# A change to a kernel

A Trainium2 kernel in Tile for eight cores. Each change is traced through the code before it is run; then its result is given, and at the end why.

## The inputs

From the reference program:

~~~python
kernel_name = 'mk_metaformer_d1_conv_nchw512_c7bd1d'
~~~

The reference program's inputs, by name, type and shape, before any split over the cores:

~~~text
x: bfloat16 [8, 512, 32, 32]
L0_conv_Wq: bfloat16 [512, 512]
L0_conv_bq: bfloat16 [512]
L0_conv_Wk: bfloat16 [512, 512]
L0_conv_bk: bfloat16 [512]
L0_conv_Wv: bfloat16 [512, 512]
L0_conv_bv: bfloat16 [512]
L0_conv_Wo: bfloat16 [512, 512]
L0_conv_bo: bfloat16 [512]
L0_ffn_Wa: bfloat16 [3, 160, 160]
L0_ffn_ba: bfloat16 [3, 160]
L0_ffn_Ws: bfloat16 [3, 160, 160]
L0_ffn_bs: bfloat16 [3, 160]
~~~

## The kernel

This version passes the check below.

~~~python
from concourse import mybir
from concourse.kernels.custom_comms.operand import get_peer_info
from concourse.masks import make_identity
F32 = mybir.dt.float32
BF = mybir.dt.bfloat16
FP16 = mybir.dt.float16
I32 = mybir.dt.int32
AF = mybir.ActivationFunctionType
ALU = mybir.AluOpType
AX = mybir.AxisListType
ENG = mybir.EngineType
MAGIC = 12582912.0
CORES = ("core_a", "core_b", "hbm")
CT_ORDER = [0, 2, 3, 1]
def input_shard_spec():
    return {"x": (CORES, None, None, None)}
def chip_cores(arm):
    by_rank = {}
    k = int(arm) - int(arm) % 8
    for p in range(8):
        other = type(arm)(k + p, n=512)
        by_rank[other.logical % 8] = other.pa
    return by_rank
def kernel(tc, ins, outs):
    nc = tc.nc
    with (
        tc.sbuf_pool(name="keep", bufs=1) as keep,
        tc.sbuf_pool(name="work", bufs=2) as work,
        tc.psum_pool(name="ps_s", bufs=2) as ps_s,
        tc.psum_pool(name="ps_o", bufs=2) as ps_o,
        tc.psum_pool(name="ps_m", bufs=2) as ps_m,
    ):
        every = [keep.tile([128, 7, 4, 512], BF, name=f"every{p}") for p in range(2)]
        early_cm = tc.sbuf_pool(name="early", bufs=1)
        with tc.collective(
            replica_groups=[list(range(8))], shared_outs=[e[:] for e in every], sems=6
        ) as cc:
            with tc.manual_schedule(engines={ENG.PE}):
                _body(tc, nc, ins, outs, keep, work, ps_s, ps_o, ps_m, every, cc, early_cm)
def _body(tc, nc, ins, outs, keep, work, ps_s, ps_o, ps_m, every, cc, early_cm):
    early = early_cm.__enter__()
    nc.scalar.preload_act_table_set("natural_log_exp_and_others")
    x = keep.tile([128, 4, 1024], BF, name="x")
    xd = ins["x"][0].rearrange("(t p) h w -> p t (h w)", p=128)
    for t in range(4):
        nc.sync.dma_start(out=x[:, t, :], in_=xd[:, t, :])
    wnat = {}
    for n in ("Wq", "Wk", "Wv", "Wo"):
        wnat[n] = (keep if n == 'Wo' else early).tile([128, 4, 512], BF, name=f"nat{n}")
        nc.sync.dma_start(out=wnat[n][:], in_=ins["L0_conv_" + n][:, :].rearrange("(t p) c -> p t c", p=128))
    bq = keep.tile([128, 4], BF, name="bq")
    nc.gpsimd.dma_start(out=bq[:], in_=ins["L0_conv_bq"].rearrange("(t p) -> p t", p=128))
    brow = keep.tile([1, 2, 512], BF, name="brow")
    nc.gpsimd.dma_start(out=brow[:, 0, :], in_=ins["L0_conv_bv"].rearrange("(o c) -> o c", o=1))
    nc.gpsimd.dma_start(out=brow[:, 1, :], in_=ins["L0_conv_bo"].rearrange("(o c) -> o c", o=1))
    ident = keep.tile([128, 128], BF, name="ident")
    make_identity(nc, ident[:])
    mean_w = keep.tile([128, 128], BF, name="mean_w")
    nc.vector.memset(mean_w[:], 1.0 / 512)
    est_w = keep.tile([128, 128], BF, name="est_w")
    nc.vector.memset(est_w[:], 1.0 / 256)
    ones1 = keep.tile([1, 128], BF, name="ones1")
    nc.vector.memset(ones1[:], 1.0)
    eps6 = keep.tile([128, 1], F32, name="eps6")
    nc.vector.memset(eps6[:], 1e-6)
    eps5 = keep.tile([128, 1], F32, name="eps5")
    nc.vector.memset(eps5[:], 1e-5)
    warm = ps_m.tile([128, 512], F32, name="warm", tag="m")
    warm_src = early.tile([128, 512], BF, name="warm_src")
    nc.vector.memset(warm_src[:], 0.0)
    for i in range(6):
        nc.tensor.matmul(warm[:], lhsT=warm_src[:, 0:128], rhs=warm_src[:], start=True, stop=True)
    xsq = early.tile([128, 4, 1024], BF, name="xsq")
    for t in range(4):
        nc.vector.tensor_tensor(out=xsq[:, t, :], in0=x[:, t, :], in1=x[:, t, :], op=ALU.mult)
    xn = keep.tile([128, 4, 1024], FP16, name="xn")
    m_ps = ps_s.tile([128, 2, 512], F32, name="m_ps", tag="s")
    s_ps = ps_s.tile([128, 2, 512], F32, name="s_ps", tag="s")
    for t in range(4):
        for dst, src in ((m_ps, x), (s_ps, xsq)):
            for n in range(2):
                nc.tensor.matmul(dst[:, n, :], lhsT=mean_w[:], rhs=src[:, t, 512 * n:512 * n + 512], start=t == 0, stop=t == 3)
    def normalize_x(n):
        msq = early.tile([128, 512], F32, name="msq", bufs=2)
        nc.scalar.activation(msq[:], m_ps[:, n, :], AF.Square)
        var = early.tile([128, 512], F32, name="var", bufs=2)
        nc.vector.tensor_tensor(out=var[:], in0=s_ps[:, n, :], in1=msq[:], op=ALU.subtract)
        lnv = early.tile([128, 512], F32, name="lnv", bufs=2)
        nc.scalar.activation(lnv[:], var[:], AF.Ln, bias=eps6[:])
        rstd = early.tile([128, 512], F32, name="rstd", bufs=2)
        nc.scalar.activation(rstd[:], lnv[:], AF.Exp, scale=-0.5)
        mr = early.tile([128, 512], FP16, name="mr", bufs=2)
        nc.vector.tensor_tensor(out=mr[:], in0=m_ps[:, n, :], in1=rstd[:], op=ALU.mult)
        for t in range(4):
            xr = early.tile([128, 512], FP16, name="xr", bufs=4)
            nc.vector.tensor_tensor(out=xr[:], in0=x[:, t, 512 * n:512 * n + 512], in1=rstd[:], op=ALU.mult)
            nc.vector.tensor_tensor(out=xn[:, t, 512 * n:512 * n + 512], in0=xr[:], in1=mr[:], op=ALU.subtract)
    wT = {n: keep.tile([128, 4, 512], BF, name=f"t{n}") for n in ("Wq", "Wk", "Wv", "Wo")}
    def transpose_w(n, ct, on_act):
        p = ps_m.tile([128, 4, 128], BF, name="p", tag="m")
        for ot in range(4):
            nc.tensor.transpose(p[:, ot, :], wnat[n][:, ot, 128 * ct:128 * ct + 128], ident[:])
        dst = wT[n][:, ct, :].rearrange("p (a b) -> p a b", a=4)
        if on_act:
            nc.scalar.activation(dst, p[:], AF.Copy)
        else:
            nc.vector.tensor_copy(dst, p[:])
    bv_rep = keep.tile([128, 512], F32, name="bv_rep")
    bo_rep = keep.tile([128, 512], F32, name="bo_rep")
    xb = keep.tile([128, 4, 1024], BF, name="xb")
    def bias_rows(i):
        p = ps_m.tile([128, 512], F32, name="p", tag="m")
        nc.tensor.matmul(p[:], lhsT=ones1[:], rhs=brow[:, i, :], start=True, stop=True)
        nc.scalar.activation((bv_rep, bo_rep)[i][:], p[:], AF.Copy)
        if i == 1:
            for t in range(4):
                for n in range(2):
                    nc.gpsimd.tensor_tensor(out=xb[:, t, 512 * n:512 * n + 512], in0=x[:, t, 512 * n:512 * n + 512],
                                            in1=bo_rep[:], op=ALU.add)
    qT = [keep.tile([128, 1024], FP16, name=f"qT{h}") for h in range(4)]
    kT = [keep.tile([128, 1024], FP16, name=f"kT{h}") for h in range(4)]
    v = keep.tile([128, 8, 8, 65], BF, name="v")
    nc.gpsimd.memset(v[:, :, :, 64:65], 1.0)
    def project_q(hp, n, on_act=False):
        p = ps_m.tile([128, 512], F32, name="p", tag="m")
        for t in range(4):
            nc.tensor.matmul(p[:], lhsT=wT["Wq"][:, t, 128 * hp:128 * hp + 128], rhs=xn[:, t, 512 * n:512 * n + 512],
                             start=t == 0, stop=t == 3)
        src = p[:].rearrange("p (cl par j jp) -> p par cl j jp", par=2, j=4, jp=2)
        dst = qT[hp][:].rearrange("p (par jp cl j) -> p par cl j jp", par=2, jp=2, j=4)
        for par in range(2):
            d, c = dst[:, par, 32 * n:32 * n + 32], src[:, par]
            if on_act:
                nc.scalar.activation(d, c, AF.Identity, bias=bq[:, hp:hp + 1])
            else:
                nc.vector.tensor_scalar(d, c, bq[:, hp:hp + 1], None, op0=ALU.add)
    def project_k(hp, n, on_act=False):
        p = ps_m.tile([128, 512], F32, name="p", tag="m")
        for t in range(4):
            nc.tensor.matmul(p[:], lhsT=wT["Wk"][:, t, 128 * hp:128 * hp + 128], rhs=xn[:, t, 512 * n:512 * n + 512],
                             start=t == 0, stop=t == 3)
        if on_act:
            nc.scalar.activation(kT[hp][:, 512 * n:512 * n + 512], p[:], AF.Copy)
        else:
            nc.vector.tensor_copy(kT[hp][:, 512 * n:512 * n + 512], p[:])
    def project_v(kt):
        p = ps_m.tile([128, 512], F32, name="p", tag="m")
        for t in range(4):
            nc.tensor.matmul(p[:], lhsT=xn[:, t, 128 * kt:128 * kt + 128], rhs=wT["Wv"][:, t, :], start=t == 0, stop=t == 3)
        nc.vector.tensor_tensor(out=v[:, kt, :, 0:64], in0=p[:].rearrange("p (h d) -> p h d", h=8),
                                in1=bv_rep[:].rearrange("p (h d) -> p h d", h=8), op=ALU.add)
    shift = [keep.tile([128, 1], F32, name=f"shift{h}") for h in range(4)]
    rm = [keep.tile([128, 2], BF, name=f"rm{h}") for h in range(4)]
    def estimate_a(hp):
        for h in range(2):
            p = ps_m.tile([128, 128], F32, name="p", tag="m")
            nc.tensor.matmul(p[:], lhsT=qT[hp][64 * h:64 * h + 64, 0:1024:8], rhs=kT[hp][64 * h:64 * h + 64, 0:1024:8],
                             start=True, stop=True)
            nc.vector.tensor_reduce(rm[hp][:, h:h + 1], p[:], axis=AX.X, op=ALU.max)
    def estimate_b(hp):
        p2 = ps_m.tile([128, 2], F32, name="p2", tag="m")
        nc.tensor.matmul(p2[:], lhsT=est_w[:], rhs=rm[hp][:], start=True, stop=True)
        neg = work.tile([128, 1], F32, name="neg")
        nc.vector.tensor_reduce(neg[:], p2[:], axis=AX.X, op=ALU.add)
        nc.vector.tensor_scalar(shift[hp][:], neg[:], -1.35 * 0.125, None, op0=ALU.mult)
    oT = [[keep.tile([128, 2, 64, 4], BF, name=f"oT{par}{hp}") for hp in range(4)] for par in range(2)]
    rc_all = keep.tile([128, 8, 8], F32, name="rc_all")
    on_of = {}
    def normalize(par, hp, h, o):
        if h == 0:
            on_of[par, hp] = work.tile([128, 2, 2, 2, 64], BF, name="on")
        on = on_of[par, hp]
        ov = o[:, 0:260].rearrange("p (t e) -> p t e", e=65)
        rc = rc_all[:, 4 * par + hp, 4 * h:4 * h + 4]
        nc.vector.reciprocal(rc, ov[:, :, 64])
        nc.vector.tensor_tensor(
            out=on[:, h].rearrange("p c j d -> p j c d"),
            in0=ov[:, :, 0:64].rearrange("p (j c) d -> p j c d", j=2),
            in1=rc.rearrange("p (j c) -> p j c", j=2).unsqueeze(3).to_broadcast([128, 2, 2, 64]),
            op=ALU.mult)
    def transpose_o(par, hp):
        on = on_of[par, hp]
        p = ps_m.tile([128, 4, 128], BF, name="p", tag="m")
        for h in range(2):
            for c in range(2):
                nc.tensor.transpose(p[:, 2 * h + c, :], on[:, h, c].rearrange("p j d -> p (j d)"), ident[:])
        nc.vector.tensor_copy(oT[par][hp][:].rearrange("p h c j -> p (h c j)"), p[:].rearrange("p a b -> p (a b)"))
    def scores(par, hp, kt):
        s = ps_s.tile([128, 2, 512], F32, name="s", tag="s")
        for h in range(2):
            nc.tensor.matmul(s[:, h, :], lhsT=kT[hp][64 * h:64 * h + 64, 128 * kt:128 * kt + 128],
                             rhs=qT[hp][64 * h:64 * h + 64, 512 * par:512 * par + 512], start=True, stop=True)
        pt = work.tile([128, 2, 512], BF, name="pt", bufs=4)
        nc.scalar.activation(pt[:], s[:], AF.Exp, bias=shift[hp][:], scale=0.125)
        return pt
    def values(o, hp, h, kt, pt):
        for t in range(4):
            nc.tensor.matmul(o[:, 65 * t:65 * t + 65], lhsT=pt[:, h, 128 * t:128 * t + 128],
                             rhs=v[:, kt, 2 * hp + h, :], start=kt == 0 and t == 0, stop=kt == 7 and t == 3,
                             skip_group_check=True)
    def attention(groups, fillers):
        pts = {}
        o = {}
        for i in range(len(groups) + 1):
            if i < len(groups):
                par, hp, kt = groups[i]
                pts[i] = [scores(par, hp, kt), scores(par, hp, kt + 1)]
            fill = list(fillers.get(i, ()))
            half = len(fill) // 2 if i < len(groups) else 0
            for f in fill[:half]:
                f()
            if i > 0:
                par, hp, kt = groups[i - 1]
                for h in range(2):
                    if kt == 0:
                        o[h] = ps_o.tile([128, 512], F32, name="o", tag="o")
                    for d in range(2):
                        values(o[h], hp, h, kt + d, pts[i - 1][d])
                    if kt == 6:
                        normalize(par, hp, h, o[h])
            for f in fill[half:]:
                f()
    nat1 = keep.tile([128, 3, 128], BF, name="nat1")
    nat2 = keep.tile([128, 3, 384], BF, name="nat2")
    nat3 = keep.tile([4, 384], BF, name="nat3")
    w1T = keep.tile([128, 3, 128], BF, name="w1T")
    w2T = keep.tile([128, 3, 3, 128], BF, name="w2T")
    w3T = keep.tile([128, 3, 4], BF, name="w3T")
    for tl in (nat1, nat2, nat3):
        nc.gpsimd.memset(tl[:], 0.0)
    for i, (wn, bn) in enumerate((("Wa", "ba"), ("Ws", "bs"))):
        w, b = ins["L0_ffn_" + wn], ins["L0_ffn_" + bn]
        col = lambda l, lo, hi: b[l, lo:hi].rearrange("(p o) -> p o", o=1)
        r = 256 + 32 * i
        q = nc.sync
        q.dma_start(out=nat1[:, i, 0:37], in_=w[0, 0:128, 0:37])
        q.dma_start(out=nat1[:, i, 37:38], in_=col(0, 0, 128))
        q.dma_start(out=nat1[32 * i:32 * i + 32, 2, 0:37], in_=w[0, 128:160, 0:37])
        q.dma_start(out=nat1[32 * i:32 * i + 32, 2, 37:38], in_=col(0, 128, 160))
        q.dma_start(out=nat2[:, i, 128 * i:128 * i + 128], in_=w[1, 0:128, 0:128])
        q.dma_start(out=nat2[:, i, r:r + 32], in_=w[1, 0:128, 128:160])
        q.dma_start(out=nat2[:, i, 320:321], in_=col(1, 0, 128))
        q.dma_start(out=nat2[32 * i:32 * i + 32, 2, 128 * i:128 * i + 128], in_=w[1, 128:160, 0:128])
        q.dma_start(out=nat2[32 * i:32 * i + 32, 2, r:r + 32], in_=w[1, 128:160, 128:160])
        q.dma_start(out=nat2[32 * i:32 * i + 32, 2, 320:321], in_=col(1, 128, 160))
        q.dma_start(out=nat3[2 * i:2 * i + 2, 128 * i:128 * i + 128], in_=w[2, 100:102, 0:128])
        q.dma_start(out=nat3[2 * i:2 * i + 2, r:r + 32], in_=w[2, 100:102, 128:160])
        q.dma_start(out=nat3[2 * i:2 * i + 2, 320:321], in_=col(2, 100, 102))
    nc.gpsimd.memset(nat1[64:65, 2, 37:38], 1.0)
    nc.gpsimd.memset(nat2[64:65, 2, 320:321], 1.0)
    for i in range(3):
        nc.gpsimd.tensor_copy(nat1[:, i, 64:102], nat1[:, i, 0:38])
    def ffn_weights(u):
        p = ps_m.tile([128, 3, 128], BF, name="p", tag="m")
        if u == 0:
            for i in range(3):
                nc.tensor.transpose(p[:, i, :], nat1[:, i, :], ident[:])
            nc.vector.tensor_copy(w1T[:], p[:])
        elif u < 4:
            for ot in range(3):
                nc.tensor.transpose(p[:, ot, :], nat2[:, ot, 128 * (u - 1):128 * u], ident[:])
            nc.vector.tensor_copy(w2T[:, u - 1], p[:])
        else:
            for i in range(3):
                nc.tensor.transpose(p[:, i, 0:4], nat3[:, 128 * i:128 * i + 128], ident[0:4, 0:4])
            nc.vector.tensor_copy(w3T[:], p[:, :, 0:4])
    fsel = keep.tile([128, 8], BF, name="fsel")
    xsel = keep.tile([128, 2], BF, name="xsel")
    nc.vector.tensor_copy(xsel[:], ident[:, 105:107])
    nc.vector.memset(fsel[:, 7:8], 0.0)
    nc.vector.tensor_copy(fsel[:, 4:7], ident[:, 0:3])
    pw = keep.tile([128, 16], BF, name="pw")
    iota = keep.tile([128, 16], F32, name="iota")
    for i in range(16):
        nc.gpsimd.memset(pw[:, i:i + 1], 2.0 ** -i)
        nc.gpsimd.memset(iota[:, i:i + 1], MAGIC + i)
    fprod = keep.tile([128, 4, 16], F32, name="fprod")
    fsum = keep.tile([128, 4], F32, name="fsum")
    nc.vector.tensor_tensor(out=fprod[:], in0=ident[:, 16:80].rearrange("p (g i) -> p g i", g=4),
                            in1=pw[:].unsqueeze(1).to_broadcast([128, 4, 16]), op=ALU.mult)
    nc.vector.tensor_reduce(fsum[:], fprod[:], axis=AX.X, op=ALU.add)
    nc.vector.tensor_copy(fsel[:, 0:4].rearrange("p (s b) -> p s b", s=2), fsum[:].rearrange("p (b s) -> p s b", b=2))
    def project_out(par, hp):
        p = ps_m.tile([128, 512], F32, name="p", tag="m")
        for j in range(4):
            nc.tensor.matmul(p[:], lhsT=oT[par][hp][:, :, :, j].rearrange("p h c -> p (h c)"), rhs=wT["Wo"][:, j, :],
                             start=j == 0, stop=j == 3)
        nc.vector.tensor_tensor(out=tt[par][:, hp, :], in0=p[:], in1=xb[:, hp, 512 * par:512 * par + 512], op=ALU.add)
        eng = nc.vector if par == 1 and hp == 3 else nc.gpsimd
        eng.tensor_tensor(out=tsq[par][:, hp, :], in0=tt[par][:, hp, :], in1=tt[par][:, hp, :], op=ALU.mult)
    st = {}
    def psum(par, shape, dt, name):
        if par == 1:
            return ps_s.tile(shape, dt, name=name, tag="s")
        return ps_m.tile(shape, dt, name=name, tag="m")
    def stats_tiles(par):
        if par == 1:
            both = ps_s.tile([128, 2, 512], F32, name="both", tag="s")
            st["pm", par], st["pq", par] = both[:, 0, :], both[:, 1, :]
        else:
            st["pm", par] = ps_m.tile([128, 512], F32, name="pm", tag="m")[:]
            st["pq", par] = ps_m.tile([128, 512], F32, name="pq", tag="m")[:]
    def stats(par, which, hps):
        src = tt[par] if which == "pm" else tsq[par]
        for hp in hps:
            nc.tensor.matmul(st[which, par], lhsT=mean_w[:], rhs=src[:, hp, :], start=hp == 0, stop=hp == 3, skip_group_check=True)
    def token_norm(par):
        pm, pq = st["pm", par], st["pq", par]
        rs = late.tile([128, 512], F32, name="rs2")
        nc.scalar.activation(rs[:], pm, AF.Square)
        nc.vector.tensor_tensor(out=rs[:], in0=pq, in1=rs[:], op=ALU.subtract)
        nc.scalar.activation(rs[:], rs[:], AF.Ln, bias=eps5[:])
        nc.scalar.activation(rs[:], rs[:], AF.Exp, scale=-0.5)
        r1 = late.tile([128, 512], FP16, name="r1")
        nc.scalar.activation(r1[:], rs[:], AF.Copy, bias=1.0)
        mr = late.tile([128, 512], FP16, name="mr2")
        nc.vector.tensor_tensor(out=mr[:], in0=pm, in1=rs[:], op=ALU.mult)
        st["rs"], st["r1"], st["mr"] = rs, r1, mr
    def features(par):
        rs, mr = st["rs"], st["mr"]
        t_ = tt[par]
        xr = late.tile([128, 512], FP16, name="xr2")
        nc.vector.tensor_tensor(out=xr[:], in0=t_[:, 0, :], in1=rs[:], op=ALU.mult)
        xl = late.tile([128, 512], FP16, name="xl")
        nc.vector.tensor_tensor(out=xl[:], in0=xr[:], in1=mr[:], op=ALU.subtract)
        bits = late.tile([128, 512], BF, name="bits")
        nc.vector.tensor_scalar(bits[:], xl[:], 0.5, None, op0=ALU.is_gt)
        st["xl"], st["bits"] = xl, bits
        feat = late.tile([128, 4, 128], BF, name="feat")
        nc.gpsimd.memset(feat[:], 0.0)
        nc.gpsimd.memset(feat[:, :, 37:38], 1.0)
        nc.gpsimd.memset(feat[:, :, 101:102], 1.0)
        st["feat"] = feat
    def results(par):
        r1, mr = st["r1"], st["mr"]
        t_ = tt[par]
        nc.vector.tensor_tensor(out=fin[par][:, 0, :], in0=t_[:, 0, :], in1=st["xl"][:], op=ALU.add)
        for slot, ct in list(enumerate(CT_ORDER))[1:]:
            c2 = late.tile([128, 512], BF, name="c2", bufs=2)
            nc.vector.tensor_tensor(out=c2[:], in0=t_[:, ct, :], in1=r1[:], op=ALU.mult)
            nc.vector.tensor_tensor(out=fin[par][:, slot, :], in0=c2[:], in1=mr[:], op=ALU.subtract)
    def hidden(par):
        feat, bits, xl = st["feat"], st["bits"], st["xl"]
        pf = psum(par, [128, 4, 16], F32, "pf")
        for k in range(4):
            nc.tensor.matmul(pf[:, k, 0:8], lhsT=bits[:, 128 * k:128 * k + 128], rhs=fsel[:], start=k == 0, stop=False,
                             skip_group_check=True)
            nc.tensor.matmul(pf[:, k, 8:10], lhsT=xl[:, 128 * k:128 * k + 128], rhs=xsel[:], start=False, stop=k == 3,
                             skip_group_check=True)
        ex = late.tile([128, 4, 4], I32, name="ex")
        nc.vector.tensor_scalar(ex[:], pf[:, :, 0:4].bitcast(I32), 23, None, op0=ALU.logical_shift_right)
        nib = late.tile([128, 4, 4], F32, name="nib")
        nc.vector.tensor_scalar(nib[:], ex[:], -1.0, 127.0, op0=ALU.mult, op1=ALU.add)
        some = late.tile([128, 4, 4], F32, name="some")
        nc.vector.tensor_scalar(some[:], nib[:], 100.0, None, op0=ALU.is_lt)
        fv = feat[:].rearrange("p k (s c) -> p k s c", s=2)
        nc.vector.tensor_tensor(out=fv[:, :, :, 0:2], in0=nib[:].rearrange("p k (s b) -> p k s b", s=2),
                                in1=some[:].rearrange("p k (s b) -> p k s b", s=2), op=ALU.mult)
        nc.vector.tensor_copy(fv[:, :, :, 35:37], pf[:, :, 8:10].unsqueeze(2).to_broadcast([128, 4, 2, 2]))
        yield
        pT = psum(par, [128, 4, 128], BF, "pT")
        for k in range(4):
            nc.tensor.transpose(pT[:, k, :], feat[:, k, :], ident[:])
        fT = late.tile([128, 512], BF, name="fT")
        nc.vector.tensor_copy(fT[:].rearrange("p (a b) -> p a b", a=4), pT[:])
        f = late.tile([128, 4, 3], F32, name="f")
        nc.vector.tensor_copy(f[:], pf[:, :, 4:7])
        msk = late.tile([128, 4, 2], F32, name="msk")
        tmp = late.tile([128, 4], F32, name="tmp")
        nc.vector.tensor_tensor(out=msk[:, :, 0], in0=f[:, :, 0], in1=f[:, :, 1], op=ALU.mult)
        nc.vector.tensor_tensor(out=tmp[:], in0=f[:, :, 0], in1=msk[:, :, 0], op=ALU.subtract)
        nc.vector.tensor_tensor(out=msk[:, :, 1], in0=tmp[:], in1=f[:, :, 2], op=ALU.mult)
        act1 = late.tile([128, 4], F32, name="act1")
        nc.vector.tensor_tensor(out=act1[:], in0=msk[:, :, 0], in1=msk[:, :, 1], op=ALU.add)
        act2 = late.tile([128, 4], F32, name="act2")
        nc.vector.tensor_scalar(act2[:], act1[:], 2.0, None, op0=ALU.mult)
        yield
        h1 = late.tile([128, 3, 2, 512], BF, name="h1")
        h2 = late.tile([128, 3, 2, 512], BF, name="h2")
        def relu(dst, src, k):
            if k % 2 == 0:
                nc.scalar.activation(dst, src, AF.Relu)
            else:
                nc.vector.tensor_scalar(dst, src, 0.0, None, op0=ALU.max)
        def hid_psum():
            if par == 1:
                two = ps_s.tile([128, 2, 512], F32, name="two", tag="s")
                return [two[:, 0, :], two[:, 1, :]]
            return [ps_m.tile([128, 512], F32, name="ph", tag="m")[:] for _ in range(2)]
        for o in range(3):
            ph = hid_psum()
            for s in range(2):
                nc.tensor.matmul(ph[s], lhsT=w1T[64 * s:64 * s + 64, o, :], rhs=fT[64 * s:64 * s + 64, :], start=True, stop=True)
            for s in range(2):
                relu(h1[:, o, s, :], ph[s], s)
            yield
        for o in range(3):
            dts = [(0, 2), (1, 2), (0, 1, 2)][o]
            ph = hid_psum()
            for s in range(2):
                for d in dts:
                    nc.tensor.matmul(ph[s], lhsT=w2T[:, d, o, :], rhs=h1[:, d, s, :], start=d == dts[0], stop=d == dts[-1])
                relu(h2[:, o, s, :], ph[s], s)
                yield
        py = psum(par, [128, 4, 2, 4], F32, "py")
        for k in range(4):
            for s in range(2):
                for d in range(3):
                    nc.tensor.matmul(py[:, k, s, :], lhsT=h2[:, d, s, 128 * k:128 * k + 128], rhs=w3T[:, d, :],
                                     start=k == 0 and s == 0 and d == 0, stop=k == 3 and s == 1 and d == 2, skip_group_check=True)
        ya = late.tile([128, 2, 4, 2, 2], F32, name="ya")
        for n in range(2):
            nc.vector.tensor_tensor(out=ya[:, n], in0=py[:, :, :, 2 * n:2 * n + 2],
                                    in1=msk[:, :, n].unsqueeze(2).unsqueeze(3).to_broadcast([128, 4, 2, 2]), op=ALU.mult)
        y = late.tile([128, 4, 2, 2], F32, name="y")
        nc.vector.tensor_tensor(out=y[:], in0=ya[:, 0], in1=ya[:, 1], op=ALU.add)
        rr = late.tile([128, 4, 2], F32, name="rr")
        nc.vector.tensor_scalar(rr[:], y[:, :, :, 0], 0.0, 15.0, op0=ALU.max, op1=ALU.min)
        rm_ = late.tile([128, 4, 2], F32, name="rm_")
        nc.vector.tensor_scalar(rm_[:], rr[:], MAGIC, None, op0=ALU.add)
        oh = late.tile([128, 4, 33], BF, name="oh")
        eq = late.tile([128, 4, 2, 16], F32, name="eq")
        nc.vector.tensor_tensor(out=eq[:], in0=rm_[:].unsqueeze(3).to_broadcast([128, 4, 2, 16]),
                                in1=iota[:].unsqueeze(1).unsqueeze(1).to_broadcast([128, 4, 2, 16]), op=ALU.is_equal)
        nc.vector.tensor_tensor(out=oh[:, :, 0:32], in0=eq[:].rearrange("p k s i -> p k (s i)"),
                                in1=act2[:].unsqueeze(2).to_broadcast([128, 4, 32]), op=ALU.mult)
        nc.vector.scalar_tensor_tensor(out=oh[:, :, 32], in0=y[:, :, 1, 1], scalar=0.5, in1=act1[:], op0=ALU.is_gt, op1=ALU.mult)
        yield
        pO = psum(par, [33, 4, 128], BF, "pO")
        for k in range(4):
            nc.tensor.transpose(pO[:, k, :], oh[:, k, :], ident[:])
        f1 = fin[par][0:33, 3, :]
        nc.vector.tensor_tensor(out=f1, in0=pO[:].rearrange("p a b -> p (a b)"), in1=f1, op=ALU.add)
    out_d = outs[0].rearrange("b (t p) h w -> b p t (h w)", p=128)
    PIECES = [[(0, 2, 0, 128)], [(2, 3, 0, 128), (3, 4, 64, 128)], [(3, 4, 0, 64)]]
    def send(par, parts):
        for arm in tc.SwitchCoreId([ENG.Pool, ENG.SP]):
            r = arm.logical % 8
            cores = chip_cores(arm)
            if r == 0 and par == 0 and 0 in parts:
                cc.wait_entry_barrier(synchronizes=[e[:] for e in every])
            for part in parts:
                sem = cc.sems[3 * par + part]
                if r != 0:
                    info = get_peer_info(arm.pa, cores[0])
                    for lo, hi, p0, p1 in PIECES[part]:
                        cc.remote_dma(every[par][p0:p1, r - 1, lo:hi, :], fin[par][p0:p1, lo:hi, :], remote_sem=sem,
                                      pid=info.peer_pid, routing_id=info.peer_routing_id, dma_engine_mask=info.peer_dma_mask)
                    continue
                n_sem = sum(bin(get_peer_info(cores[q], arm.pa).peer_dma_mask).count("1") for q in range(1, 8))
                cc.wait_inc(sem, n_sem * len(PIECES[part]), acquire=[every[par][p0:p1, :, lo:hi, :] for lo, hi, p0, p1 in PIECES[part]])
                for b in range(8):
                    for lo, hi, p0, p1 in PIECES[part]:
                        src = fin[par][p0:p1, lo:hi, :] if b == 0 else every[par][p0:p1, b - 1, lo:hi, :]
                        cts = CT_ORDER[lo:hi]
                        step = cts[1] - cts[0] if len(cts) > 1 else 1
                        nc.sync.dma_start(out=out_d[b][p0:p1, cts[0]:cts[-1] + 1:step, 512 * par:512 * par + 512], in_=src)
    def later(f, *args):
        return lambda: f(*args)
    def hidden_of(par):
        yield from hidden(par)
    normalize_x(0)
    for ct in range(4):
        transpose_w("Wq", ct, True)
    for ct in range(4):
        transpose_w("Wk", ct, True)
    project_q(0, 0, True)
    project_k(0, 0, True)
    normalize_x(1)
    for ct in range(4):
        transpose_w("Wv", ct, True)
    bias_rows(0)
    project_v(0)
    project_v(1)
    project_q(0, 1, True)
    project_k(0, 1, True)
    early_cm.__exit__(None, None, None)
    late_cm = tc.sbuf_pool(name="late", bufs=1, reuse_waits="tile")
    late = late_cm.__enter__()
    tt = [late.tile([128, 4, 512], BF, name=f"t{par}") for par in range(2)]
    tsq = [late.tile([128, 4, 512], BF, name=f"tsq{par}") for par in range(2)]
    fin = [late.tile([128, 4, 512], BF, name=f"fin{par}") for par in range(2)]
    estimate_a(0)
    estimate_b(0)
    groups = [(par, hp, kt) for par in range(2) for hp in range(4) for kt in range(0, 8, 2)]
    fillers = {i: [] for i in range(len(groups) + 1)}
    for i in range(3):
        fillers[i] += [later(project_v, 2 + 2 * i), later(project_v, 3 + 2 * i)]
    for hp in range(1, 4):
        g = 4 * hp - 4
        units = [later(project_q, hp, 0), later(project_k, hp, 0), later(project_q, hp, 1), later(project_k, hp, 1),
                 later(estimate_a, hp), later(estimate_b, hp)]
        at = [1, 2, 3, 3, 3, 3] if hp == 1 else [0, 1, 2, 2, 3, 3]
        for u, d in zip(units, at):
            fillers[g + d].append(u)
    def add(i, *f):
        fillers[i].append(later(*f))
    hid0 = hidden_of(0)
    step0 = lambda: next(hid0, None)
    add(4, bias_rows, 1)
    for j in range(4):
        add(12 + j, transpose_w, "Wo", j, False)
    for u in range(5):
        add(13 + u // 2, ffn_weights, u)
    for par in range(2):
        for hp in range(4):
            g = 16 * par + 4 * hp + 5
            if g <= len(groups):
                fillers[g].insert(0, later(transpose_o, par, hp))
    for j in range(4):
        add(18 + j // 2, project_out, 0, j)
    add(20, stats_tiles, 0)
    add(20, stats, 0, "pm", range(4))
    add(20, stats, 0, "pq", range(4))
    add(20, token_norm, 0)
    add(21, features, 0)
    add(21, results, 0)
    add(21, send, 0, (0, 1))
    add(21, project_out, 1, 0)
    for g in (23, 24, 25, 25, 26, 26, 27, 27, 28, 28, 29, 30, 31):
        add(g, step0)
    add(25, project_out, 1, 1)
    add(30, project_out, 1, 2)
    add(31, send, 0, (2,))
    add(32, stats_tiles, 1)
    add(32, stats, 1, "pm", range(3))
    add(32, stats, 1, "pq", range(3))
    attention(groups, fillers)
    transpose_o(1, 3)
    project_out(1, 3)
    stats(1, "pm", (3,))
    stats(1, "pq", (3,))
    token_norm(1)
    features(1)
    results(1)
    for _ in hidden(1):
        pass
    send(1, (0, 1, 2))
    late_cm.__exit__(None, None, None)
~~~

## The check

Each version is built for the chip and then run in the instruction-level simulator with its race detector on. The run must end, and the outputs must be finite and agree with the reference within bounds. A version can fail by a data race, a semaphore race, a deadlock, NaN or inf, wrong values, a read of memory that it has not written, or a refusal by the build. The simulator fills memory that was never written with NaN and refuses most reads of bytes that still belong to an earlier tile. Tile gives a tile its slot at its first write; tiles of one tag take their slots in the order in which the code first writes them, while other ready work may be reordered; a deadlock over slots is found when the kernel is built. The race detector takes semaphore waits and drains, with what follows from them, as order. Queue order serves between TensorE's matmuls and transposes, except in the row-tile case below; on another engine it does not order a compute instruction's write after an earlier compute instruction's read, whatever the distance. It also counts as data races, when nothing orders them, two engines on one PSUM bank and 32-partition quadrant, reads included; two matmuls from different row tiles of one tiling mode into one bank and quadrant; and two Pool instructions in which different Q7 cores both read or both write the same 16 partitions, the cores being counted from each operand's start partition. A wait on an engine's compute instruction covers its earlier compute instructions. Most reads of SBUF or PSUM bytes last written under another tensor's name are refused, padding included.

## Change 1, to the kernel above

~~~diff
--- before.py
+++ after.py
@@ -10,6 +10,7 @@
 AX = mybir.AxisListType
 ENG = mybir.EngineType
 MAGIC = 12582912.0
+RC_LO, RC_HI = 1e-25, 1e28
 CORES = ("core_a", "core_b", "hbm")
 CT_ORDER = [0, 2, 3, 1]
 def input_shard_spec():
@@ -61,6 +62,8 @@
     nc.vector.memset(est_w[:], 1.0 / 256)
     ones1 = keep.tile([1, 128], BF, name="ones1")
     nc.vector.memset(ones1[:], 1.0)
+    ones_p = keep.tile([128, 1], BF, name="ones_p")
+    nc.vector.memset(ones_p[:], 1.0)
     eps6 = keep.tile([128, 1], F32, name="eps6")
     nc.vector.memset(eps6[:], 1e-6)
     eps5 = keep.tile([128, 1], F32, name="eps5")
@@ -198,10 +201,12 @@
             nc.tensor.matmul(o[:, 65 * t:65 * t + 65], lhsT=pt[:, h, 128 * t:128 * t + 128],
                              rhs=v[:, kt, 2 * hp + h, :], start=kt == 0 and t == 0, stop=kt == 7 and t == 3,
                              skip_group_check=True)
-    def attention(groups, fillers):
+    def attention(groups, fillers, before):
         pts = {}
         o = {}
         for i in range(len(groups) + 1):
+            for f in before.get(i, ()):
+                f()
             if i < len(groups):
                 par, hp, kt = groups[i]
                 pts[i] = [scores(par, hp, kt), scores(par, hp, kt + 1)]
@@ -220,6 +225,45 @@
                         normalize(par, hp, h, o[h])
             for f in fill[half:]:
                 f()
+    flag = [keep.tile([1, 1], I32, name=f"flag{par}") for par in range(2)]
+    def check_sums(par):
+        rcs = rc_all[:, 4 * par:4 * par + 4, :]
+        inside = work.tile([128, 4, 8], F32, name="inside")
+        nc.vector.tensor_scalar(inside[:], rcs, RC_LO, RC_HI, op0=ALU.max, op1=ALU.min)
+        nc.vector.tensor_tensor(out=inside[:], in0=inside[:], in1=rcs, op=ALU.is_equal)
+        low = work.tile([128, 1], BF, name="low")
+        nc.vector.tensor_reduce(low[:], inside[:].rearrange("p a b -> p (a b)"), axis=AX.X, op=ALU.min)
+        n_ok = ps_m.tile([1, 1], F32, name="n_ok", tag="m")
+        nc.tensor.matmul(n_ok[:], lhsT=low[:], rhs=ones_p[:], start=True, stop=True)
+        nc.vector.tensor_scalar(flag[par][:], n_ok[:], 127.5, None, op0=ALU.is_lt)
+    def attention_by_row_max(par, scratch):
+        pr, ptx = scratch[:, 0:2, :], scratch[:, 2:4, :].rearrange("p a (b c) -> p (a b) c", c=128)
+        for hp in range(4):
+            on = work.tile([128, 2, 2, 2, 64], BF, name="on")
+            on_of[par, hp] = on
+            for h in range(2):
+                rows = slice(64 * h, 64 * h + 64)
+                for qt in range(4):
+                    q0 = 512 * par + 128 * qt
+                    s = ps_s.tile([128, 2, 512], F32, name="s", tag="s")
+                    for n in range(2):
+                        nc.tensor.matmul(s[:, n, :], lhsT=qT[hp][rows, q0:q0 + 128], rhs=kT[hp][rows, 512 * n:512 * n + 512],
+                                         start=True, stop=True)
+                    top = work.tile([128, 1], F32, name="top")
+                    nc.vector.tensor_reduce(top[:], s[:].rearrange("p a b -> p (a b)"), axis=AX.X, op=ALU.max)
+                    nc.vector.tensor_scalar(top[:], top[:], -0.125, None, op0=ALU.mult)
+                    nc.scalar.activation(pr, s[:], AF.Exp, bias=top[:], scale=0.125)
+                    p = ps_m.tile([128, 8, 128], BF, name="p", tag="m")
+                    for kt in range(8):
+                        nc.tensor.transpose(p[:, kt, :], pr[:, kt // 4, 128 * (kt % 4):128 * (kt % 4) + 128], ident[:])
+                    nc.vector.tensor_copy(ptx, p[:])
+                    o = ps_m.tile([128, 65], F32, name="o", tag="m")
+                    for kt in range(8):
+                        nc.tensor.matmul(o[:], lhsT=ptx[:, kt, :], rhs=v[:, kt, 2 * hp + h, :], start=kt == 0, stop=kt == 7)
+                    rc = work.tile([128, 1], F32, name="rc")
+                    nc.vector.reciprocal(rc[:], o[:, 64:65])
+                    nc.vector.tensor_scalar(on[:, h, qt % 2, qt // 2, :], o[:, 0:64], rc[:], None, op0=ALU.mult)
+            transpose_o(par, hp)
     nat1 = keep.tile([128, 3, 128], BF, name="nat1")
     nat2 = keep.tile([128, 3, 384], BF, name="nat2")
     nat3 = keep.tile([4, 384], BF, name="nat3")
@@ -507,6 +551,19 @@
             g = 16 * par + 4 * hp + 5
             if g <= len(groups):
                 fillers[g].insert(0, later(transpose_o, par, hp))
+    def mend(par):
+        v_ = nc.values_load(flag[par][:], min_val=0, max_val=1)
+        with tc.If(v_ == 1):
+            attention_by_row_max(par, tsq[1])
+            if par == 1:
+                for hp in range(4):
+                    project_out(1, hp)
+                stats_tiles(1)
+                stats(1, "pm", range(4))
+                stats(1, "pq", range(4))
+                token_norm(1)
+    add(17, check_sums, 0)
+    before = {18: [later(mend, 0)]}
     for j in range(4):
         add(18 + j // 2, project_out, 0, j)
     add(20, stats_tiles, 0)
@@ -525,12 +582,14 @@
     add(32, stats_tiles, 1)
     add(32, stats, 1, "pm", range(3))
     add(32, stats, 1, "pq", range(3))
-    attention(groups, fillers)
+    attention(groups, fillers, before)
+    check_sums(1)
     transpose_o(1, 3)
     project_out(1, 3)
     stats(1, "pm", (3,))
     stats(1, "pq", (3,))
     token_norm(1)
+    mend(1)
     features(1)
     results(1)
     for _ in hidden(1):
~~~

### Trace

1. The diff, hunk by hunk.
 - Constants `RC_LO, RC_HI`.
 - `ones_p`, a [128,1] BF tile in `keep`, memset to 1.0.
 - `attention` takes `before`, run at the head of trip `i`.
 - `flag[0..1]` ([1,1] I32, keep). `check_sums` uses `inside`, `low` (work) and `n_ok` (ps_m, tag "m").
 - `attention_by_row_max` uses `on`, `top`, `rc` (work), `s` (tag "s"), `p` and `o` (tag "m"), with `tsq[1]` as scratch.
 - `mend(par)`: `values_load`, then a `tc.If`; for par 1 its body repeats `project_out`, `stats_tiles`, `stats`, `token_norm`. `check_sums(0)` is a filler of trip 17, `mend(0)` stands before trip 18.
 - The tail calls `check_sums(1)` after attention and `mend(1)` between `token_norm(1)` and `features(1)`.

2. Space, because the kernel is nearly full. Bytes per partition, each tile rounded to 32. In `keep`: `every` 57344, `x`/`xn`/`xb` 24576, natWo 4096, `wT` 16384, `qT`+`kT` 16384, `v` 8320, `oT` 8192, the bias replicas 4096, `brow` 2048, ffn weights 6944, the rest about 2080: 150464. `work`: `pt` 8192, `on` 2048, `neg` 64, so 10304. `late`: the three pairs 24576, the token tiles 10240, the `hidden` tiles 14752, so 49568; `early` is smaller, 44032. New: `ones_p` 32, flags 64, `inside` 256, `low`, `top`, `rc` 64 each, so 544. That gives 210880, which fits, barring scratch inside helpers that is not printed.

3. PSUM. ps_s takes 2×2 banks, ps_o 2, ps_m 2: eight. The new `p` [128,8,128] BF is 2048 bytes, one bank; `n_ok` and `o` are below a bank. No pool grows.

4. `check_sums(0)`: are all the reciprocals written? `normalize` writes `rc_all[:, 4 * par + hp, 4 * h:4 * h + 4]` at trip i for group i−1 with kt 6. The last par 0 group is 15, so trip 16 completes rows 0..3; the check runs in trip 17. For par 1, trip 32 completes rows 4..7 and `check_sums(1)` follows. Covered.

5. What is the flag? `inside` is `rc` clamped to [1e-25, 1e28] and compared for equality with `rc`. A max and min that return their input give 1.0. The passing kernel's sums are finite and its shift follows the score maxima, so reciprocals near either end of fifty decades are not expected. `low` is then 1.0 in each partition, `n_ok` = 128 (lhsT [128,1], rhs `ones_p` [128,1]), and `is_lt` 127.5 gives 0. The min into BF of 0 or 1 is exact. VectorE takes `n_ok` as its one PSUM input. Legal; the flag is 0 and both If bodies are skipped at run time.

6. `mend(0)` not taken. Its body is still traced in Python. It rebinds `on_of[0, hp]`, but the outer `transpose_o(0, 3)` was already traced in trip 17 (16·0 + 12 + 5), and nothing reads `on_of[0, ...]` later. `oT[0][hp]` is the same `keep` tile, written by the earlier `transpose_o` calls, so `project_out(0, j)` in trips 18 and 19 finds its bytes. `tsq[1]` is the same tile object and is next written outside the If by `project_out(1, 0)`. `on_of[1, 0]` is first made in trip 20. Does any name leave this body unwritten? None is read after it.

7. Slot supply around `mend(0)`: the `s` tiles of trip 17 are consumed by their Exp; `o[0]`, `o[1]` of par 1 sit in ps_o, which the body does not use (its `o` has tag "m"). No slot cycle shows. How waits for slots inside an untaken branch are placed is not printed.

8. `mend(1)` calls `token_norm(1)` inside the If. That function does
 `rs = late.tile([128, 512], F32, name="rs2")`, likewise `r1` and `mr2`, and ends with
 `st["rs"], st["r1"], st["mr"] = rs, r1, mr`.
 Tiles of tag rs2 so far: the first from `token_norm(0)` in trip 20, the second from the outer `token_norm(1)`, the third from the call under `tc.If(v_ == 1)`. `late` has bufs=1, so all three use one slot. Python executes the `st[...]` assignment whatever the flag will be.

9. Who reads them next? `features(1)` follows `mend(1)`: `rs, mr = st["rs"], st["mr"]`, then
 `nc.vector.tensor_tensor(out=xr[:], in0=t_[:, 0, :], in1=rs[:], op=ALU.mult)`.
 Here `rs` is the third tile. Its only writers, starting with `nc.scalar.activation(rs[:], pm, AF.Square)`, lie in the skipped body. So with flag 0 no instruction has written the third tile when this executes. The slot still holds the numbers of the second tile, which would be arithmetically right, but under another tensor's name. The check refuses most reads of bytes last written under another tensor's name.

10. Could a reassignment restore the second tile? Between `mend(1)` and `features(1)` nothing touches `st`, and the If has no Else that writes the third tile. `mr` in `features` and `r1`, `mr` in `results` have the same defect. The other tiles touched in the body (`tt[1]`, `tsq[1]`, `oT[1]`) are long-lived objects, and `st["pm", 1]`, `st["pq", 1]` are not read after it.

11. Anything earlier that stops it? The outer `token_norm(1)` has finished with tile two's readers inside itself (`mr2` is computed there), so tile three's slot can be released, and no deadlock follows at build. `values_load` takes a [1,1] I32 SBUF operand written by `check_sums`. The taken-path hazards on PSUM never execute with flag 0.

12. Weighing. Space closes by some 2 KiB and the sum check writes all it reads. The fault met first on the expected flag is in the tail: `features(1)` reads the rs2 tile whose only writers stand in an untaken branch, on every schedule. The forecast is a refused read of bytes that belong to an earlier tile; the remaining doubt is whether the builder objects before the run, or sees the single slot as the same memory.

Verdict before the run: it reads memory that it has not written, or goes out of bounds (chance of passing: 10 in 100).

### Result

The version read memory that it had not written, or went out of bounds.

~~~text
concourse.bass_interp.WorkerFailure: Worker process crashed during simulation: 2 (exit code 1)
Worker 2 raised RuntimeError: Attempt to read data for sbuf tensor rs2_7961 (id: 342) accessed memory that's potentially conflicting with
- rs2_6944 (line 353, id: 271)
~~~

## Trying a fix

Step 9 found this: `features(1)` reads `rs2_7961`, the tile that `token_norm(1)` creates in the skipped `If`, while `rs2_6944` (line 353) wrote the slot, by the order of the numbers likely the outer call. A repair can make the body rewrite the outer `rs`, `r1` and `mr`.

~~~diff
--- before.py
+++ after.py
@@ -349,14 +349,14 @@
         for hp in hps:
             nc.tensor.matmul(st[which, par], lhsT=mean_w[:], rhs=src[:, hp, :], start=hp == 0, stop=hp == 3, skip_group_check=True)
-    def token_norm(par):
+    def token_norm(par, again=False):
         pm, pq = st["pm", par], st["pq", par]
-        rs = late.tile([128, 512], F32, name="rs2")
+        rs = st["rs"] if again else late.tile([128, 512], F32, name="rs2")
         nc.scalar.activation(rs[:], pm, AF.Square)
         nc.vector.tensor_tensor(out=rs[:], in0=pq, in1=rs[:], op=ALU.subtract)
         nc.scalar.activation(rs[:], rs[:], AF.Ln, bias=eps5[:])
         nc.scalar.activation(rs[:], rs[:], AF.Exp, scale=-0.5)
-        r1 = late.tile([128, 512], FP16, name="r1")
+        r1 = st["r1"] if again else late.tile([128, 512], FP16, name="r1")
         nc.scalar.activation(r1[:], rs[:], AF.Copy, bias=1.0)
-        mr = late.tile([128, 512], FP16, name="mr2")
+        mr = st["mr"] if again else late.tile([128, 512], FP16, name="mr2")
         nc.vector.tensor_tensor(out=mr[:], in0=pm, in1=rs[:], op=ALU.mult)
         st["rs"], st["r1"], st["mr"] = rs, r1, mr
@@ -562,5 +562,5 @@
                 stats(1, "pm", range(4))
                 stats(1, "pq", range(4))
-                token_norm(1)
+                token_norm(1, True)
     add(17, check_sums, 0)
     before = {18: [later(mend, 0)]}
~~~

With flag 0, `features(1)` and `results(1)` read tiles that the outer `token_norm(1)` wrote; with flag 1 the body rewrites those same tiles. No pool grows, and three tile requests disappear. The rebound `on_of` and `st["pm", 1]`, `st["pq", 1]` have no later reader outside the branch. What remains is a fault hidden behind the first, in slot or semaphore bookkeeping across the skipped body or in the sends after it, which the first run may not have reached. Chance of passing: 77 in 100.

The patched version passed the check.

The pass confirms that the code after the join may read the second set of `rs`, `r1` and `mr`; the patched version was not run on a chip. The patch cures the fault: both outcomes of the flag leave written tiles behind, and nothing of the change is given up. The refusal points to flag 0 in the tail, so neither run shows that the fallback computes right values.

## Why change 1 failed

For most reads, a tile read after a run-time branch must have been written on every outcome: before the branch, in the arm that runs, or after the join ahead of the read. The trap rests on two facts: Python traces the body and rebinds `st` whatever the flag, and with flag 0 the run skips the body's instructions. Before the change `token_norm` was called only outside any `If`, so each set stored in `st` was written before `features` and `results` read it.

On a chip the slot would by the code hold the second set's values for the same `tt[1]`, which are the right ones, because `late` gives each of these tags a single slot (not run). For flag 0 the patch therefore changes no number: it makes the readers name the tiles that were written, so that Tile orders them behind those writes.

The trace in hindsight. Steps 8 and 9 decided it, and step 10 rightly found nothing that rebinds `st` before the read. Step 2 recounted: `keep` 150464, `work` 10304, `late` 49568 make 210336, plus 544 is 210880 of about 212,800; that the build went through agrees. Step 11's claim that no deadlock follows at build held, and step 12's two doubts are settled by the first run. Step 5 rested on a guess about the size of the sums; the refusal itself supports flag 0 in the tail, since a body that ran would have written the tile. The patched version would write its tiles with either flag, so its pass adds nothing on that point. Step 7 left the waits in an untaken branch open; the first run reached the tail without trouble from `mend(0)`, and the patched version ran to the end.

To carry over. When a helper that makes tiles and stores them in a Python dictionary is called under a run-time `tc.If`, check which tile the code after the join reads and whether it is written when the branch is not taken.
